# Rescheduling the first-layer loop: line products, high/low splits, edge-key rounds and warm-up matmuls across the tensor, scalar and vector engines

A Trainium2 kernel in raw Bass, reviewed for correctness before it was run.

## The reference

~~~python
import numpy as np
import jax
import jax.numpy as jnp
def _softmax(x, axis=-1):
    return jax.nn.softmax(x, axis=axis)
def _gelu(x):
    return jax.nn.gelu(x, approximate=True)
def _silu(x):
    return jax.nn.silu(x)
def _sigmoid(x):
    return jax.nn.sigmoid(x)
def _layernorm(x, axis=-1, eps=1e-05):
    m = jnp.mean(x, axis=axis, keepdims=True)
    v = jnp.var(x, axis=axis, keepdims=True)
    return (x - m) / jnp.sqrt(v + eps)
def _scatter_add(tgt, idx, src, axis=0):
    return tgt.at[idx].add(src)
def _segment_sum(src, seg, n):
    return jax.ops.segment_sum(src, seg, n)
kernel_name = 'mk_gnn_ffn_d1_gnn_r32_88c1e4'
def setup_inputs(seed: int=0):
    np.random.seed(seed)
    _w = jnp.asarray
    def _rec_inputs():
        import jax
        import jax.numpy as jnp
        _gk = jax.random.key(seed)
        x = -0.0002117 + 1 * jax.random.normal(jax.random.fold_in(_gk, 1), (3125, 256), jnp.float32)
        _s = jax.random.randint(jax.random.fold_in(_gk, 2), (25000,), 0, 3125, jnp.int32)
        _d = jax.random.randint(jax.random.fold_in(_gk, 3), (25000,), 0, 3125, jnp.int32)
        _loop = jnp.arange(3125, dtype=jnp.int32)
        src = jnp.concatenate([_s, _d, _loop])
        dst = jnp.concatenate([_d, _s, _loop])
        _o = jnp.argsort(dst, stable=True)
        src = src[_o]
        dst = dst[_o]
        return (x, src, dst)
    x, src, dst = _rec_inputs()
    def _L0_gnn_setup():
        import jax, jax.numpy as jnp
        import numpy as np
        N_NODES = 3125
        N_EDGES = 100000
        IN_CH = 256
        OUT_CH = 256
        key = jax.random.key(seed)
        k1, k2, k3, k4, k5 = jax.random.split(key, 5)
        x = jax.random.normal(k1, (N_NODES, IN_CH), dtype=jnp.float32)
        src = jax.random.randint(k2, (N_EDGES,), 0, N_NODES, dtype=jnp.int64)
        dst = jax.random.randint(k3, (N_EDGES,), 0, N_NODES, dtype=jnp.int64)
        bound = 1.0 / np.sqrt(IN_CH)
        weight = jax.random.uniform(k4, (IN_CH, OUT_CH), minval=-bound, maxval=bound, dtype=jnp.float32)
        bias = jax.random.uniform(k5, (OUT_CH,), minval=-bound, maxval=bound, dtype=jnp.float32)
        return {'x': x, 'src': src, 'dst': dst, 'weight': weight, 'bias': bias}
    _L0_gnn_all = _L0_gnn_setup()
    _L0_gnn_in = {k: v for k, v in _L0_gnn_all.items() if k in ('weight', 'bias')}
    del _L0_gnn_all
    def _L0_ffn_setup():
        import jax, jax.numpy as jnp
        import numpy as np
        from jax import lax
        key = jax.random.key(seed)
        B, T, I, H = (64, 64, 256, 256)
        ks = jax.random.split(key, 13)
        s = 1.0 / np.sqrt(H)
        def w(k, shape):
            return jax.random.uniform(k, shape, jnp.float32, -s, s)
        return {'x': jax.random.normal(ks[0], (B, T, I), jnp.float32), 'U_i': w(ks[1], (I, H)), 'V_i': w(ks[2], (H, H)), 'b_i': w(ks[3], (H,)), 'U_f': w(ks[4], (I, H)), 'V_f': w(ks[5], (H, H)), 'b_f': w(ks[6], (H,)), 'U_c': w(ks[7], (I, H)), 'V_c': w(ks[8], (H, H)), 'b_c': w(ks[9], (H,)), 'U_o': w(ks[10], (I, H)), 'V_o': w(ks[11], (H, H)), 'b_o': w(ks[12], (H,))}
    _L0_ffn_all = _L0_ffn_setup()
    _L0_ffn_in = {k: v for k, v in _L0_ffn_all.items() if k in ('U_i', 'V_i', 'b_i', 'U_f', 'V_f', 'b_f', 'U_c', 'V_c', 'b_c', 'U_o', 'V_o', 'b_o')}
    del _L0_ffn_all
    return {'x': x, 'src': src, 'dst': dst, 'L0_gnn_weight': _L0_gnn_in['weight'], 'L0_gnn_bias': _L0_gnn_in['bias'], 'L0_ffn_U_i': _L0_ffn_in['U_i'], 'L0_ffn_V_i': _L0_ffn_in['V_i'], 'L0_ffn_b_i': _L0_ffn_in['b_i'], 'L0_ffn_U_f': _L0_ffn_in['U_f'], 'L0_ffn_V_f': _L0_ffn_in['V_f'], 'L0_ffn_b_f': _L0_ffn_in['b_f'], 'L0_ffn_U_c': _L0_ffn_in['U_c'], 'L0_ffn_V_c': _L0_ffn_in['V_c'], 'L0_ffn_b_c': _L0_ffn_in['b_c'], 'L0_ffn_U_o': _L0_ffn_in['U_o'], 'L0_ffn_V_o': _L0_ffn_in['V_o'], 'L0_ffn_b_o': _L0_ffn_in['b_o']}
def reference(x, src, dst, L0_gnn_weight, L0_gnn_bias, L0_ffn_U_i, L0_ffn_V_i, L0_ffn_b_i, L0_ffn_U_f, L0_ffn_V_f, L0_ffn_b_f, L0_ffn_U_c, L0_ffn_V_c, L0_ffn_b_c, L0_ffn_U_o, L0_ffn_V_o, L0_ffn_b_o):
    import jax
    import jax.numpy as jnp
    def _L0_gnn_ref(x, src, dst, weight, bias):
        import jax, jax.numpy as jnp
        import numpy as np
        N_NODES = 3125
        N_EDGES = 100000
        IN_CH = 256
        OUT_CH = 256
        h = jnp.matmul(x, weight) + bias
        agg = jax.ops.segment_sum(h[src], dst, num_segments=N_NODES)
        deg = jax.ops.segment_sum(jnp.ones((src.shape[0],), dtype=h.dtype), dst, num_segments=N_NODES)
        deg = jnp.maximum(deg, 1.0)[:, None]
        return agg / deg
    def _L0_ffn_ref(x, U_i, V_i, b_i, U_f, V_f, b_f, U_c, V_c, b_c, U_o, V_o, b_o):
        import jax, jax.numpy as jnp
        import numpy as np
        from jax import lax
        B, T, _ = x.shape
        H = U_i.shape[1]
        xt = jnp.swapaxes(x, 0, 1)
        xi = xt @ U_i + b_i
        xf = xt @ U_f + b_f
        xg = xt @ U_c + b_c
        xo = xt @ U_o + b_o
        h0 = jnp.zeros((B, H), x.dtype)
        c0 = jnp.zeros((B, H), x.dtype)
        def step(carry, xs):
            h, c = carry
            xi_t, xf_t, xg_t, xo_t = xs
            i_t = jax.nn.sigmoid(xi_t + h @ V_i)
            f_t = jax.nn.sigmoid(xf_t + h @ V_f)
            g_t = jnp.tanh(xg_t + h @ V_c)
            o_t = jax.nn.sigmoid(xo_t + h @ V_o)
            c_new = h * c + i_t * g_t
            h_new = o_t * jnp.tanh(c_new)
            return ((h_new, c_new), h_new)
        (_, _), hs = lax.scan(step, (h0, c0), (xi, xf, xg, xo))
        return jnp.swapaxes(hs, 0, 1)
    x = x + _L0_gnn_ref(_layernorm(x, axis=-1), src, dst, L0_gnn_weight, L0_gnn_bias)
    x = x + _L0_ffn_ref(_layernorm(x, axis=-1)[None], L0_ffn_U_i, L0_ffn_V_i, L0_ffn_b_i, L0_ffn_U_f, L0_ffn_V_f, L0_ffn_b_f, L0_ffn_U_c, L0_ffn_V_c, L0_ffn_b_c, L0_ffn_U_o, L0_ffn_V_o, L0_ffn_b_o)[0]
    return x
_drawn_inputs = setup_inputs
def setup_inputs(seed=0):
    import zlib
    import numpy as np
    out = dict(_drawn_inputs(seed))
    spreads = {}
    factors = {'L0_ffn_V_i': 8.0,
     'L0_ffn_b_i': 22.853,
     'L0_ffn_V_c': 3.851,
     'L0_ffn_b_c': 7.032,
     'L0_ffn_V_o': 8.0,
     'L0_ffn_b_o': 8.0}
    for name, (base, spread) in spreads.items():
        noise = np.random.default_rng([zlib.crc32(name.encode()), seed]).standard_normal(out[name].shape)
        drawn = base * np.exp(spread * noise) if base else spread * noise
        out[name] = jnp.asarray(drawn.astype(out[name].dtype))
    for name, factor in factors.items():
        out[name] = (out[name] * factor).astype(out[name].dtype)
    return out
~~~

## The kernel before

This version passed the check below.

Parts that the change does not touch are left out, as marked.

~~~python
from contextlib import ExitStack
import concourse.bass as bass
from concourse import mybir
F32 = mybir.dt.float32
I32 = mybir.dt.int32
U32 = mybir.dt.uint32
F16 = mybir.dt.float16
ALU = mybir.AluOpType
ACT = mybir.ActivationFunctionType
AX_X = mybir.AxisListType.X
P = 128
EPS = 1e-5
NODE_BLOCK = 125
RUN = 5
WINDOWS = 125
HOT_WINDOWS = 4
STEPS = 25
FIRST_GROUP = 2
HIDDEN = 24
SHARP = 21
FULL = 24
STATE_TOL = 2.0 ** -18
def kernel_body(nc, x, src, dst, dst_src, w_gnn, b_gnn, U_i, V_i, b_i, U_c, V_c, b_c, U_o, V_o, b_o, out):
    N, D = x.shape
    E = src.shape[0]
    H = U_i.shape[1]
    DH = D // P
    HH = H // P
    CHUNKS = N // STEPS
    NB = NODE_BLOCK
    BLOCKS = N // NB
    GROUPS_S = STEPS // RUN
    EDGE_ROWS = 125
    EDGE_COLS = E // EDGE_ROWS
    ROW_PARTS = 5
    ROW_LEN = EDGE_COLS // ROW_PARTS
    WIN_EDGES = P
    NW = GROUPS_S * WINDOWS
    WIN_BATCHES = GROUPS_S
    WIN_ROWS = CHUNKS
    KEYS = RUN * BLOCKS
    OUTS = -(-WINDOWS // HOT_WINDOWS)
    GROUPS = WIN_BATCHES * OUTS
    KEYS_WIDE = GROUPS * HOT_WINDOWS
    LINE = 2 * D + 2
    MT = 3 * HH
    G_RUN = 8
    X_CHUNK = 5
    COLS = [(0, (CHUNKS + 1) // 2), ((CHUNKS + 1) // 2, CHUNKS)]
# ... lines 50 to 53 left out
    NORMS = [(0, 5), (5, 10), (10, 15), (15, 25)]
    B_LOW = 32
    CONSTS, LATER = 4, 6
    assert OUTS * HOT_WINDOWS == P and BLOCKS == NORMS[-1][1]
    SIXTEENTHS = NB // 16 * 16
    SPLIT = [(0, SIXTEENTHS), (SIXTEENTHS, NB)]
    assert EDGE_ROWS == NB
    h_dram = nc.dram_tensor("h_dram", (N, LINE), F16, kind="Internal").ap()
    x1_dram = nc.dram_tensor("x1_dram", (N, D), F32, kind="Internal").ap()
    ORDER_S = [(FIRST_GROUP + g) % GROUPS_S for g in range(GROUPS_S)]
    ORDER = [RUN * s + r for s in ORDER_S for r in range(RUN)]
    with ExitStack() as ctx:
        def sb(name, shape, dt=F32):
            return ctx.enter_context(nc.sbuf_tensor(name, shape, dt))
        def ps(name, shape, dt=F32):
            return ctx.enter_context(nc.psum_tensor(name, shape, dt))
        def sem(name):
            return ctx.enter_context(nc.semaphore(name))
        x_sb = sb("x_sb", [NB, BLOCKS, D])
        COUNTS_AT = 3 * RUN * MT * CHUNKS
        COUNTS_LEN = RUN * BLOCKS * P // 2
# ... lines 75 to 113 left out
        C_START = RUN
        c_st = sb("c_st", [P, RUN + 1, HH, CHUNKS])
        before_c = c_st[:, :, :, :].rearrange("p a m k -> p (a m k)")
        LATE_KEYS = (3, 5)
# ... lines 118 to 141 left out
        RING = 6
        hots = sb("hots", [P, RING, 2, HOT_WINDOWS // 2, P, 2], F16)
        kp = sb("kp", [P, GROUPS, 2, HOT_WINDOWS], F16)
        PART, KEY = 0, 1
# ... lines 146 to 177 left out
        TB = 2
# ... lines 179 to 187 left out
        NEAR_TESTS = 6
# ... lines 189 to 195 left out
        EARLY_SUMS = 8
# ... lines 197 to 204 left out
        KEY_ROUNDS = [(0, 1), (1, 3), LATE_KEYS]
# ... lines 206 to 216 left out
        PLACE_LATE_KEYS, TURN_LATE_KEYS = 100, 106
# ... lines 218 to 338 left out
        DONE = 3 * STEPS - RUN * FIRST_GROUP
        LAST_ROUND = DONE - STEPS
        POST = DONE - HIDDEN
# ... lines 342 to 368 left out
        OUT_ALL = [(step, d) for step in range(STEPS) for d in range(HH)]
        PRODUCTS = [(0, 0), (1, 0), (0, 1)]
        SUM_AFTER = 4
        assert FULL == HIDDEN
        FINISH_AT, NORM_AT, TURN_AT, HIGH_AT, LOW_AT = 36, 55, 53, 54, 63
        GATES_AT, GATES_STEP = 62, 8
        FIRST_LATER = (12, 11, 8)
        FIRST_GATES, FIRST_GATES_STEP, FIRST_TURN_LATER = 99, 4, 3
        LAST_AT = {FINISH_AT: (561, 580, 605, 630), NORM_AT: (575, 587, 622, 632), TURN_AT: (576, 588, 625, 632),
                   HIGH_AT: (577, 588, 625, 637), LOW_AT: (579, 589, 626, 634)}
        PLACES_END = 650
# ... lines 380 to 390 left out
        ROUND = 3.0 * 2.0 ** 22
        PAIRS = 11
        BATCHES = [(TB * b, TB * b + TB) for b in range(PAIRS)] + [(b, b + 1) for b in range(TB * PAIRS, BLOCKS)]
        UNITS = MT // 2
# ... lines 395 to 400 left out
        LAST_GATES = {PAIRS - 1: (580, 582, 584), PAIRS: (593, 595, 597), PAIRS + 1: (629, 630, 631),
                      PAIRS + 2: (640, 641, 642)}
        LAST_GATES_OUT = {PAIRS - 1: (581, 583, 585), PAIRS: (595, 596, 599), PAIRS + 1: (630, 631, 632),
                          PAIRS + 2: (639, 641, PLACES_END)}
        def gates_at(w, out=False):
            last = LAST_GATES_OUT if out else LAST_GATES
            def place(b, j1, u):
# ... lines 408 to 413 left out
        E_SEED, E_PRODUCTS, E_GATE, E_OUT, E_OUT_GATE, E_TANH, E_CELL, E_STATE = 1, 7, 8, 13, 14, 17, 18, 25
        E_LOW = 26
        LATE = 20
        LATE_O = bank[3]
# ... lines 418 to 421 left out
        LATE_PARTS = {20: late_parts(571, 577, 578, 581, 585),
# ... lines 423 to 426 left out
        LOW_PRODUCTS = 634
        BITS_LATE = 520
        BITS_FULL = 638
# ... lines 430 to 438 left out
                        at += FIRST_TURN_LATER
                if w == at:
                    return t
            return 0
        def early_cols(t):
            n = CHUNKS - 1 if ends_round(t) else CHUNKS
            return slice(0, n), slice(CHUNKS - n, CHUNKS)
        def z_by_pool(j):
            return j >= 11 and j % 2 == 1 or j >= 20
        def zs_pool(j):
            return sum(z_by_pool(u) for u in range(j + 1))
        def low_by_dve(t):
            return t >= BLOCKS - 4
        def lows_dve(t):
            return sum(low_by_dve(u) for u in range(t + 1))
        def lows_act(t):
            return t + 1 - lows_dve(t)
        PLACE_KEYS, TURN_KEYS = (4, 8), (5, 11)
        HOTS_FROM, HOTS_LATER = 6, 3
        WARM_TOPS, WARM_FIRST, WARM_EACH = 8, 21, 1
        HOTS_AHEAD = 3
        FIRST_HOTS = OUTS + HOTS_AHEAD
        HOTS_OF = [0] * HOTS_FROM + [2, 2, 1, 2, 1, 1, 1] + [2] * 11 + [0]
        assert len(HOTS_OF) == BLOCKS and sum(HOTS_OF) == OUTS
        def first_hots(j):
            return range(sum(HOTS_OF[:max(0, min(j, BLOCKS))]), sum(HOTS_OF[:max(0, min(j + 1, BLOCKS))]))
        def first_counts(j):
            return first_hots(j - HOTS_LATER)
        def windows_of(k):
            g, i = divmod(k, OUTS)
            return g * WINDOWS + min(HOT_WINDOWS * i, WINDOWS)
        def early_bank(t, m0):
            return LATE_O if t >= LATE and m0 > 0 else ps_early
        def gates_bank(unit):
            return bank[4] if unit >= PAIRS * UNITS and unit < len(BATCHES) * UNITS and unit % 2 == 0 else bank[6]
        def tiles_of(eng, one):
            one(0, 0)
            with eng.Fori(0, (EDGE_COLS - 3) // 2) as i:
                one(i * 2 + 1, 1)
# ... lines 478 to 497 left out
        def _(sp):
# ... lines 499 to 517 left out
            for n, (U, V, b) in enumerate(((U_i, V_i, b_i), (U_c, V_c, b_c), (U_o, V_o, b_o))):
                sp.dma_start(U_sb[:, :, n, :], U.rearrange("(a p) h -> p a h", p=P)).then_inc(weights_in, 16)
                sp.dma_start(V_sb[:, :, n, :], V.rearrange("(a p) h -> p a h", p=P)).then_inc(weights_in, 16)
                with nc.allow_non_contiguous_dma("bias columns"):
                    sp.dma_start(gb[:, n, :], b.rearrange("(a p) -> p a", p=P)).then_inc(weights_in, 16)
            sp.wait_ge(later_set, LATER)
            sp.wait_ge(line_low_act, lows_act(BLOCKS - 1))
            sp.wait_ge(line_low_dve, lows_dve(BLOCKS - 1))
            sp.dma_start(h_dram.rearrange("(j p) f -> p j f", p=NB), line).then_inc(line_stored, 16)
            def store_x1(g):
                ts = slice(RUN * ORDER_S[g], RUN * (ORDER_S[g] + 1))
# ... lines 529 to 539 left out
            def all_out():
                sp.wait_ge(out_done, 16 * len(SPLIT) * len(pieces))
            def general_blocks():
                sp.dma_start(x_sb[:, :, :], x_steps).then_inc(g_in, 16)
# ... lines 544 to 548 left out
                sp.wait_ge(x1_stored, 2 * 16 * GROUPS_S)
                sp.wait_ge(gx_ready, MT * (len(BATCHES) + BLOCKS))
            def outputs():
                sp.dma_start(x_sb[:, :, :], x1_steps).then_inc(x1_back, 16)
                for s in range(GROUPS_S):
                    sp.wait_ge(out_ready, HH * (STEPS + RUN * (s + 1)))
                    store_out(RUN * s, RUN * (s + 1), out_again)
                sp.wait_ge(out_again, 16 * len(SPLIT) * GROUPS_S)
            where_far(sp, general_blocks, None, outputs, all_out)
            all_out()
        @block.gpsimd
        def _(pool):
            later = list(range(FIRST_GROUP, GROUPS_S))
            n_later = len(later)
            nc.gpsimd.iota(row_thr[:, 0:n_later * CHUNKS], pattern=[[RUN, n_later], [STEPS, CHUNKS]],
                           base=RUN * FIRST_GROUP, channel_multiplier=0,
                           allow_small_or_imprecise_dtypes=True).then_inc(iotas, 1)
            nc.gpsimd.iota(row_thr[:, n_later * CHUNKS:NW], pattern=[[RUN, GROUPS_S - n_later], [STEPS, CHUNKS]],
                           base=0, channel_multiplier=0, allow_small_or_imprecise_dtypes=True).then_inc(iotas, 1)
            nc.gpsimd.iota(col_thr[:, 0:n_later], pattern=[[RUN, n_later]], base=RUN * FIRST_GROUP,
                           channel_multiplier=STEPS, allow_small_or_imprecise_dtypes=True).then_inc(iotas, 1)
            nc.gpsimd.iota(col_thr[:, n_later:GROUPS_S], pattern=[[RUN, GROUPS_S - n_later]], base=0,
                           channel_multiplier=STEPS, allow_small_or_imprecise_dtypes=True).then_inc(iotas, 1)
            nc.gpsimd.memset(ones_col[:, :], 1.0).then_inc(col_set, 1)
            nc.gpsimd.memset(hots[:, :, 0, :, KEYS:P, :], 0.0).then_inc(hot_pads, 1)
# ... lines 574 to 578 left out
            nc.gpsimd.iota(iota[:, :, :], pattern=[[1, P], [0, 2]], base=0, channel_multiplier=0,
                           allow_small_or_imprecise_dtypes=True).then_inc(consts, 1)
            nc.gpsimd.memset(ones_row[:, :], 1.0).then_inc(consts, 1)
            pool.wait_ge(consts, 4)
            pool.wait_ge(before_ready, ROW_PARTS)
            nc.gpsimd.memset(late_edges[96:P, :], -1.0).then_inc(late_pads, 1)
            nc.gpsimd.memset(edges_p[96:P, :], -1.0).then_inc(later_set, 1)
            pool.wait_ge(later_set, 1)
            nc.gpsimd.memset(ones16[:, :], 0.0).then_inc(ones_zero, 1)
            pool.wait_ge(ones_zero, 1)
            nc.gpsimd.memset(ones16[0:1, :], 1.0).then_inc(later_set, 1)
            nc.gpsimd.memset(ones16[B_LOW:B_LOW + 1, :], 1.0).then_inc(later_set, 1)
            pool.wait_ge(later_set, 3)
            nc.gpsimd.tensor_scalar(minus_one[:, :], ident[0:NB, 0:NB], -1.0, None, ALU.mult).then_inc(later_set, 1)
            pool.wait_ge(later_set, 4)
            pool.wait_ge(rows_known, 1)
            for b in range(WIN_BATCHES):
# ... lines 596 to 599 left out
            for b in range(WIN_BATCHES):
                pool.wait_ge(starts_known, 1 + [b < b1 for b0, b1 in KEY_ROUNDS].index(True))
                to = win_edges[:, b, :, :] if b < LATE_KEYS[0] else late_win[:, b - LATE_KEYS[0], :, :]
                pool.indirect_dma_start(
# ... lines 604 to 645 left out
            for turn in range(BLOCKS):
                if turn == 3:
                    pool.wait_ge(edges_ps, len(KEY_ROUNDS))
                    nc.gpsimd.memset(c_st[:, :, :, :], 0.0).then_inc(e_start, 1)
                if 3 <= turn < BLOCKS - 1:
# ... lines 651 to 713 left out
        def _(act):
            act.dma_start(w_sb[:, 0:DH * D].rearrange("p (d h) -> p d h", d=DH),
                          w_gnn.rearrange("(a p) h -> p a h", p=P)).then_inc(w_in, 16)
            with nc.allow_non_contiguous_dma("bias to every partition"):
                act.dma_start(w_sb[:, DH * D:(DH + 1) * D], b_gnn.partition_broadcast(P)).then_inc(w_in, 16)
            def deviation(n):
                j0, j1 = NORMS[n]
# ... lines 721 to 723 left out
            def first_norm(j):
                act.wait_ge(rstd_ready, 1 + [j < j1 for j0, j1 in NORMS].index(True))
                if j >= 4:
                    act.wait_ge(zT_ps, j - 3)
                nc.scalar.activation(z[:, j % 4, :], x_sb[:, j, :], ACT.Identity, bias=shift[:, j:j + 1],
                                     scale=rstd[:, j:j + 1]).then_inc(z_ready, 1)
            def copy_keys(n):
                act.wait_ge(edges_ps, n + 1)
                for b in range(*KEY_ROUNDS[n]):
                    slot = 0 if b == 0 else 2 * ((b - 1) % 2)
                    nc.scalar.activation(
                        kp[:, b * OUTS:(b + 1) * OUTS, :, :].rearrange("p k a g -> p a k g"),
                        bank[7][:, slot * P:(slot + 2) * P].rearrange("p (a k g) -> p a k g", a=2, g=HOT_WINDOWS),
                        ACT.Copy).then_inc(keys_ready, 1)
            def line_high(t):
                act.wait_ge(line_ps, t + 1)
                nc.scalar.activation(line[:, t, D:2 * D], bank[t % 2][0:NB, 0:D], ACT.Copy).then_inc(line_hi, 1)
            def line_low(t):
                act.wait_ge(line_left, lows_act(t))
                nc.scalar.activation(line[:, t, 0:D], bank[t % 2][0:NB, 0:D], ACT.Copy).then_inc(line_low_act, 1)
            def counts_out(w):
                group, last, full = out_group(w)
# ... lines 746 to 758 left out
                                     ACT.Copy).then_inc(counted, 1)
            gate_scale = act.alloc_register("gate_scale")
            gx_factor = act.alloc_register("gx_factor")
            act.wait_ge(consts, 1)
            nc.scalar.activation(sd[0:1, 0:1], ones[0:1, 0:1], ACT.Sqrt).then_inc(table_set, 1)
            act.wait_ge(scales_ready, 1)
            nc.scalar.activation(W16[:, 0, :, :], w_sb[:, 0:DH * D].rearrange("p (d h) -> p d h", d=DH), ACT.Copy,
                                 scale=w_scale[:, 0:1]).then_inc(w_hi, 1)
            nc.scalar.activation(b16[:, :], w_sb[0:B_LOW + 1, DH * D:(DH + 1) * D], ACT.Copy,
                                 scale=w_scale[0:B_LOW + 1, 0:1]).then_inc(b_hi, 1)
            deviation(0)
            first_norm(0)
            for j in range(BLOCKS + 3):
                if j == 3:
                    deviation(1)
                if j == 7:
                    deviation(2)
                if j == 13:
                    deviation(3)
                if j + 1 < BLOCKS and not z_by_pool(j + 1):
                    first_norm(j + 1)
                if j < BLOCKS:
                    act.wait_ge(zT_ps, j + 1)
                    if j >= 3:
                        act.wait_ge(line_ps, j - 2)
                    nc.scalar.activation(zT[:, j % 3, 0, :, :],
                                         bank[5 + j % 2][:, 0:DH * NB].rearrange("p (d n) -> p d n", d=DH),
                                         ACT.Copy).then_inc(zT_hi, 1)
                if j in TURN_KEYS:
                    copy_keys(TURN_KEYS.index(j))
                for k in first_counts(j):
                    counts_out(windows_of(k + 1) - 1)
                if 0 <= j - 3 and not low_by_dve(j - 3):
                    line_low(j - 3)
                if 0 <= j - 2 < BLOCKS:
                    line_high(j - 2)
            tile = 0
            def gates_out(at, n):
                nonlocal tile
                if tile == 0:
                    act.wait_ge(gx_scales_ready, 4)
                    act.reg_load(gx_factor, gx_scale[0:1, 0:1].bitcast(I32))
                act.wait_ge(gx_ps, tile // 2 + 1)
                for half in range(2):
                    m = tile % MT
                    nc.scalar.activation(
                        gx[:, at:at + n, m, :],
                        gates_bank(tile // 2)[:, half * TB * NB:half * TB * NB + n * NB].rearrange(
# ... lines 807 to 830 left out
            def early_tanh(t):
# ... lines 832 to 834 left out
                act.wait_ge(e_c, t)
                nc.scalar.activation(tc_w[:, :, of], c_st[:, c_after(t), :, to], ACT.Tanh, scale=0.5).then_inc(e_tc, 1)
            UV_HIGH = (56, 62, 68, 74, 80, 86)
            for w in range(PLACES_END):
# ... lines 839 to 908 left out
            act.wait_ge(bits_set, 1)
            act.wait_ge(gx_ready, MT * len(BATCHES) - 2)
            seed_ig(0, at_gx(HIDDEN + 1))
            gates_out(BLOCKS - 1, 1)
            act.wait_ge(gx_ready, MT * len(BATCHES))
            seed_o(0, at_gx(HIDDEN + 1))
            seed_ig(1, at_gx(HIDDEN + 1))
# ... lines 916 to 940 left out
            def general_blocks():
                for j in range(BLOCKS):
                    general_block(j)
                act.wait_ge(gx_ready, MT * (len(BATCHES) + BLOCKS))
                act.wait_ge(bits_set, 2)
            def run_round(done, starts):
# ... lines 947 to 974 left out
                gates(1, 0, done + STEPS)
            where_far(act, general_blocks, run_round, None)
        @block.tensor
        def _(pe):
            pe.wait_ge(col_set, 1)
            for k in range(ROW_PARTS):
                pe.wait_ge(before_ready, k + 1)
                for b in range(WIN_BATCHES):
                    mm = nc.tensor.matmul(bank[7][0:WIN_ROWS, b:b + 1], before[:, k, b * WIN_ROWS:(b + 1) * WIN_ROWS],
                                          ones_col[0:EDGE_ROWS, 0:1], start=(k + b == 0), stop=(k == ROW_PARTS - 1),
                                          skip_group_check=True)
            mm.then_inc(before_ps, 1)
            def keep_busy(n):
                for _ in range(n):
                    nc.tensor.matmul(bank[3][:, 0:2 * P], iota[:, :, 0], iota[:, :, :].rearrange("p n g -> p (n g)"),
                                     start=True, stop=True)
            def turn_tops(n0, n1, to, times):
                pe.wait_ge(w_max_ready, times)
                for n in range(n0, n1):
                    mm = nc.tensor.transpose(to[0:1, (n - n0) * P:(n - n0 + 1) * P], w_max[:, n:n + 1], ident[:, :])
                mm.then_inc(w_max_turned, 1)
            def spread_tops(n0, n1, to, times):
                pe.wait_ge(w_max_one, times)
                nc.tensor.matmul(to[:, 2 * P:2 * P + n1 - n0], ones_row[:, :], w_one[:, n0:n1], start=True, stop=True
                                 ).then_inc(w_max_all, 1)
            pe.wait_ge(consts, CONSTS)
            pe.wait_ge(hot_pads, 1)
# ... lines 1002 to 1005 left out
            def turn_keys(n):
# ... lines 1007 to 1012 left out
                for b in range(b0, b1):
                    for a in (PART, KEY):
                        mm = nc.tensor.transpose(edges_at(a, b), edge_columns(a, b), ident[:, :])
                mm.then_inc(edges_ps, 1)
            def count(w):
                group, pos, _ = out_group(w)
                if pos == 0:
                    pe.wait_ge(hot_ready, group + 1)
                if pos == 0 and group >= 3:
                    pe.wait_ge(counted, group - 2)
                ring, g = group % RING, pos
                nc.tensor.matmul(ps_count[group % 3][:, pos * KEYS:(pos + 1) * KEYS],
                                 hots[:, ring, 0, g // 2, :, g % 2], hots[:, ring, 1, g // 2, 0:KEYS, g % 2],
                                 start=True, stop=True).then_inc(count_ps, 1)
            def sums(turn, s):
                of = counts[turn // RUN % 2][:, turn % RUN, s, :]
                nc.tensor.matmul(sum_bank(turn)[:, 0:D + 1], of, line[:, s, D:2 * D + 1],
                                 start=(s == 0), stop=False, skip_group_check=True)
                return nc.tensor.matmul(sum_bank(turn)[:, 0:D], of, line[:, s, 0:D],
                                        start=False, stop=(s == BLOCKS - 1), skip_group_check=True)
            for j in range(BLOCKS + 3):
                if j < BLOCKS:
                    if z_by_pool(j):
                        pe.wait_ge(z_pool, zs_pool(j))
                    else:
                        pe.wait_ge(z_ready, j + 1 - zs_pool(j))
                    if j >= 2:
                        pe.wait_ge(zT_ready, j - 1)
                    for d in range(DH):
                        mm = nc.tensor.transpose(bank[5 + j % 2][:, d * NB:(d + 1) * NB],
                                                 z[:, j % 4, d * P:(d + 1) * P], ident[0:NB, 0:NB])
                    mm.then_inc(zT_ps, 1)
                for k in first_counts(j):
                    for w in range(windows_of(k), windows_of(k + 1)):
                        count(w)
                t = j - 2
                if 0 <= t < BLOCKS:
                    pe.wait_ge(zT_ready, t + 1)
                    if t == 0:
                        pe.wait_ge(later_set, 4)
                        pe.wait_ge(w_split, 1)
                        pe.wait_ge(b_split, 1)
                    if t >= 2 and low_by_dve(t - 2):
                        pe.wait_ge(line_low_dve, lows_dve(t - 2))
                    elif t >= 2:
                        pe.wait_ge(line_low_act, lows_act(t - 2))
                    nc.tensor.matmul(bank[t % 2][0:NB, 0:D], ones16[:, :], b16[:, :], start=True, stop=False)
                    parts = [(d, w_part, z_part) for w_part, z_part in PRODUCTS for d in range(DH)]
                    for n, (d, w_part, z_part) in enumerate(parts):
                        mm = nc.tensor.matmul(bank[t % 2][0:NB, 0:D], zT[:, t % 3, z_part, d, :],
                                              W16[:, w_part, d, :], start=False, stop=(n == len(parts) - 1))
                    mm.then_inc(line_ps, 1)
                t = j - 3
                if t >= 0 and not low_by_dve(t):
                    pe.wait_ge(line_hi, t + 1)
                    nc.tensor.matmul(bank[t % 2][0:NB, 0:D], minus_one[:, :], line[:, t, D:2 * D], start=False,
                                     stop=True, skip_group_check=True).then_inc(line_left, 1)
                if j in TURN_KEYS:
                    turn_keys(TURN_KEYS.index(j))
                if j < HOTS_FROM + HOTS_LATER:
                    keep_busy(WARM_EACH)
                if j == BLOCKS + 2:
                    pe.wait_ge(counted, OUTS)
                    pe.wait_ge(keys_ready, KEY_ROUNDS[len(TURN_KEYS) - 1][1])
                    pe.wait_ge(later_set, LATER)
                    pe.wait_ge(line_low_act, lows_act(EARLY_SUMS - 1))
                    pe.wait_ge(line_low_dve, lows_dve(EARLY_SUMS - 1))
                    for s in range(EARLY_SUMS):
                        sums(0, s)
            def turn_z2(t):
                pe.wait_ge(z2_ready, t + 1)
                if t >= 1:
                    pe.wait_ge(z2T_ready, t)
                for d in range(DH):
                    mm = nc.tensor.transpose(ps_zT[:, d * NB:(d + 1) * NB], z2[:, t % 2, d * P:(d + 1) * P],
                                             ident[0:NB, 0:NB])
                mm.then_inc(z2T_ps, 1)
            tile = 0
            def gates_x(n_blocks, buf, turned):
# ... lines 1092 to 1096 left out
                if tile >= 2:
                    pe.wait_ge(gx_ready, tile - (2 if gates_bank(at_unit) is not gates_bank(at_unit - 1) else 0))
                if at_unit == PAIRS * UNITS + 1:
                    pe.wait_ge(counted, GROUPS_S * OUTS)
                at_bank = gates_bank(at_unit)
                for n, (w_part, z_part) in enumerate(PRODUCTS):
# ... lines 1103 to 1112 left out
                tile += 2
                mm.then_inc(gx_ps, 1)
            def early_products(t, m0, m1):
                pe.wait_ge(e_seed, 2 * t - (1 if m0 == 0 else 0))
# ... lines 1117 to 1127 left out
                if not whole_ig:
                    mm.then_inc(e_ps, 1)
            def early_product(to, m0, m1, v_part, h_part):
                for m in range(m0, m1):
                    for d in range(HH):
# ... lines 1133 to 1136 left out
            def early_low():
                pe.wait_ge(e_lo, 1)
                early_product(ps_early, 0, 2 * HH, *PRODUCTS[2]).then_inc(e_ps, 1)
            def set_bits(have=()):
                for q, (c0, c1) in enumerate(COLS):
                    for to, m in ((ps_g[q], 2 * HH), (ps_x[q], HH)):
                        if any(to is b for b in have):
                            continue
                        mm = nc.tensor.matmul(to[:, 0:m * (c1 - c0)], V16[:, 0, 0, 0:P],
                                              V16[:, 0, 0, 0:m * (c1 - c0)], start=True, stop=True)
                mm.then_inc(bits_set, 1)
            for w in range(PLACES_END):
                if w + WINDOWS < NW:
# ... lines 1150 to 1156 left out
                if w == 108:
                    pe.wait_ge(keys_ready, WIN_BATCHES)
                    pe.wait_ge(uv_hi, 6)
                    nc.tensor.matmul(ps_early[:, 0:2 * HH * CHUNKS], V16[:, 0, 0, 0:P],
                                     V16[:, 0, 0, 0:2 * HH * CHUNKS], start=True, stop=True).then_inc(bits_early, 1)
                if w == BITS_LATE:
                    pe.wait_ge(counted, GROUPS_S * OUTS)
                    nc.tensor.matmul(LATE_O[:, 0:HH * CHUNKS], V16[:, 0, 0, 0:P],
                                     V16[:, 0, 0, 0:HH * CHUNKS], start=True, stop=True).then_inc(bits_late, 1)
                if w == BITS_FULL:
                    pe.wait_ge(x1_ready, BLOCKS)
# ... lines 1168 to 1179 left out
                if 0 <= t < BLOCKS and (t > 0 or s >= EARLY_SUMS):
                    if t == 0 and s == EARLY_SUMS:
                        pe.wait_ge(line_low_act, lows_act(BLOCKS - 1))
                        pe.wait_ge(line_low_dve, lows_dve(BLOCKS - 1))
                    if s == 0:
                        if t % RUN == 0:
                            pe.wait_ge(counted, (t // RUN + 1) * OUTS)
                        if t == RUN:
                            pe.wait_ge(pads_set, 1)
# ... lines 1189 to 1191 left out
                    if s == BLOCKS - 1:
                        mm.then_inc(sum_ps, 1)
                t = block_at(w, TURN_AT)
                if t is not None:
                    turn_z2(t)
            pe.wait_ge(covered_ready, 1)
            nc.tensor.matmul(ps_one[0:1, 0:1], covered[:, :], ones[:, 0:1], start=True, stop=True
                             ).then_inc(covered_ps, 1)
            def multiply(q, m0, m1, to, part, last):
                c0, c1 = COLS[q]
                n = c1 - c0
# ... lines 1203 to 1294 left out
        def _(dve):
# ... lines 1296 to 1321 left out
            def largest(n0, n1):
                settle()
                nc.vector.tensor_scalar(w_max[:, n0:n1], w_max[:, n0:n1], 2.0 ** -100, None, ALU.max
                                        ).then_inc(w_max_ready, 1)
            def chunk_stats(j0, j1):
                for j in range(j0, j1):
                    if j % X_CHUNK == 0:
                        dve.wait_ge(x_in[j // X_CHUNK], 16 * len(SPLIT))
                    nc.vector.bn_stats(stats[:, j, :], x_sb[:, j, :]).then_inc(stats_ready, 1)
            def chunk_to_root(n):
# ... lines 1332 to 1354 left out
            def top(n0, n1, of, times):
                dve.wait_ge(w_max_turned, times)
                nc.vector.tensor_reduce(w_one[:, n0:n1], of[0:1, 0:(n1 - n0) * P].rearrange("p (n k) -> p n k", k=P),
                                        AX_X, ALU.max).then_inc(w_max_one, 1)
            def scales(n0, n1, scale_to, of, times):
                dve.wait_ge(w_max_all, times)
# ... lines 1361 to 1378 left out
            def split_weights():
                dve.wait_ge(w_hi, 1)
                nc.vector.scalar_tensor_tensor(out=W16[:, 1, :, :],
                                               in0=w_sb[:, 0:DH * D].rearrange("p (d h) -> p d h", d=DH),
                                               scalar=w_scale[:, 0:1], in1=W16[:, 0, :, :], op0=ALU.mult,
                                               op1=ALU.subtract).then_inc(w_split, 1)
                low = slice(B_LOW, B_LOW + 1)
                dve.wait_ge(b_hi, 1)
                nc.vector.scalar_tensor_tensor(out=b16[low, :], in0=w_sb[low, DH * D:(DH + 1) * D],
                                               scalar=w_scale[low, 0:1], in1=b16[low, :], op0=ALU.mult,
                                               op1=ALU.subtract).then_inc(b_split, 1)
            def window_starts(n):
                b0, b1 = KEY_ROUNDS[n]
# ... lines 1392 to 1402 left out
            def edge_places(n):
# ... lines 1404 to 1416 left out
                nc.vector.scalar_tensor_tensor(out=key, in0=key, scalar=float(STEPS), in1=of_src,
                                               op0=ALU.mult, op1=ALU.add).then_inc(edges_placed, 1)
            def one_hots(k):
                if k % OUTS == 0:
                    dve.wait_ge(keys_ready, k // OUTS + 1)
                if k >= RING:
                    dve.wait_ge(count_ps, windows_of(k - RING + 1))
# ... lines 1424 to 1431 left out
            dve.wait_ge(before_ps, 1)
            nc.vector.tensor_scalar(row_i, rows_ps, 1.0, 0.0, ALU.subtract, ALU.max).then_inc(rows_known, 1)
            counted_op(nc.vector.tensor_scalar(row_f, rows_ps, 1.0, 0.0, ALU.subtract, ALU.max))
            largest(0, 1)
# ... lines 1436 to 1446 left out
            def zT_low(t):
                dve.wait_ge(zT_hi, t + 1)
                nc.vector.tensor_tensor(zT[:, t % 3, 1, :, :],
                                        bank[5 + t % 2][:, 0:DH * NB].rearrange("p (d n) -> p d n", d=DH),
                                        zT[:, t % 3, 0, :, :], ALU.subtract).then_inc(zT_ready, 1)
            def line_low(t):
                dve.wait_ge(line_hi, t + 1)
                nc.vector.tensor_tensor(line[:, t, 0:D], bank[t % 2][0:NB, 0:D], line[:, t, D:2 * D],
                                        ALU.subtract).then_inc(line_low_dve, 1)
            def uv_extreme(n, w):
                if n == 1:
                    dve.wait_ge(weights_in, 16 * 9)
                extreme(n, w[:, :, :, :].rearrange("p d n h -> p (d n h)"))
            for j in range(BLOCKS + 3):
                if j < BLOCKS:
                    zT_low(j)
                if j >= 3 and low_by_dve(j - 3):
                    line_low(j - 3)
                if j == 0:
                    chunk_stats(7, 10)
                if j == 1:
                    window_starts(1)
                    chunk_to_root(1)
                if j == 2:
                    chunk_deviation(1)
                    window_starts(2)
                if j == 3:
                    chunk_stats(10, 13)
                if j in PLACE_KEYS:
                    edge_places(PLACE_KEYS.index(j))
                if j == 5:
                    chunk_stats(13, 15)
                    chunk_to_root(2)
                if j == 7:
                    chunk_deviation(2)
                if 9 <= j < 12:
                    chunk_stats(15 + 3 * (j - 9), 18 + 3 * (j - 9))
                if j == 12:
                    chunk_stats(24, 25)
                    chunk_to_root(3)
                if j == 13:
                    chunk_deviation(3)
                for k in first_hots(j):
                    one_hots(k)
                if j == 16:
                    uv_extreme(1, U_sb)
            for k in range(OUTS, FIRST_HOTS):
                one_hots(k)
            def finish(j, turn):
                if turn == 0:
                    dve.wait_ge(scales_ready, 1)
                dve.wait_ge(sum_ps, turn + 1)
                number = sum_bank(turn)[0:NB, D:D + 1]
                link(nc.vector.tensor_scalar(inv[:, :], number, 1.0, w_scale[0:NB, 0:1], ALU.max, ALU.mult))
                link(nc.vector.reciprocal(inv[:, :], inv[:, :]))
                nc.vector.scalar_tensor_tensor(out=x_sb[:, j, :], in0=sum_bank(turn)[0:NB, 0:D], scalar=inv[:, 0:1],
                                               in1=x_sb[:, j, :], op0=ALU.mult, op1=ALU.add).then_inc(x1_ready, 1)
                dve.wait_ge(x1_ready, turn + 1)
                link(nc.vector.bn_stats(stats[:, j, :], x_sb[:, j, :]))
# ... lines 1506 to 1518 left out
            def count_covered():
                def key_test(to, value, op):
                    link(nc.vector.tensor_scalar(to.rearrange("p (k g) -> p k g", g=HOT_WINDOWS), kp[:, :, KEY, :],
                                                 value, None, op))
# ... lines 1523 to 1555 left out
            def early_exact(t):
# ... lines 1557 to 1564 left out
                dve.wait_ge(e_h, t - SHARP + 2)
                nc.vector.tensor_tensor(h16[:, 1, :, :], to, h16[:, 0, :, :], ALU.subtract).then_inc(e_lo, 1)
            UV_LOW = {69: 0, 74: 1, 79: 2, 128: 3, 152: 4, 165: 5}
            for w in range(PLACES_END):
# ... lines 1569 to 1607 left out
            def cell(q, turn, c, c0, c1):
                dve.wait_ge(ig_ready[q], turn)
                nc.vector.scalar_tensor_tensor(out=c_st[:, c, :, c0:c1], in0=hc[:, q, :, 0:c1 - c0], scalar=0.5,
                                               in1=ig[:, q, :, 0:c1 - c0], op0=ALU.mult, op1=ALU.add
                                               ).then_inc(c_ready[q], 1)
            def state(q, to, n):
                return nc.vector.scalar_tensor_tensor(out=to, in0=gate[:, q, 2 * HH:MT, 0:n], scalar=1.0,
                                                      in1=tc[:, q, :, 0:n], op0=ALU.add, op1=ALU.mult)
# ... lines 1616 to 1789 left out
_INS = ['x', 'src', 'dst', 'L0_gnn_weight', 'L0_gnn_bias', 'L0_ffn_U_i', 'L0_ffn_V_i', 'L0_ffn_b_i',
        'L0_ffn_U_c', 'L0_ffn_V_c', 'L0_ffn_b_c', 'L0_ffn_U_o', 'L0_ffn_V_o', 'L0_ffn_b_o']
def kernel(**inputs):
# ... lines 1793 to 1798 left out
    for name in _INS:
        a = _np.ascontiguousarray(inputs[name])
        arrays[f"in_{name}_dram"] = a
        args.append(nc.dram_tensor(f"in_{name}_dram", a.shape, _mybir.dt.from_np(a.dtype), kind="ExternalInput").ap())
        if name == "dst":
            a = _np.ascontiguousarray(_np.stack([inputs["dst"], inputs["src"]], axis=1))
            arrays["in_dst_src_dram"] = a
            args.append(nc.dram_tensor("in_dst_src_dram", a.shape, _mybir.dt.from_np(a.dtype),
                                       kind="ExternalInput").ap())
    args.append(nc.dram_tensor("out_0_dram", inputs["x"].shape, _mybir.dt.float32, kind="ExternalOutput").ap())
# ... lines 1809 to 1812 left out
~~~

## The change

The change moves the second round of edge keys later (`PLACE_KEYS` to 13, `TURN_KEYS` to 16). From turn `CATCH_UP` on it runs each block's line products one turn earlier, so the loop over blocks needs `BLOCKS + 2` turns instead of `BLOCKS + 3`. Every second low half after that point goes to the vector engine, to relieve the scalar engine and drop the subtracting matmul for those blocks. Extra warm-up matmuls fill tensor-engine idle time, and the one-hot and statistics work is spread anew over the turns.

~~~diff
--- before.py
+++ after.py
@@ -447,22 +447,28 @@
             return j >= 11 and j % 2 == 1 or j >= 20
         def zs_pool(j):
             return sum(z_by_pool(u) for u in range(j + 1))
         def low_by_dve(t):
-            return t >= BLOCKS - 4
+            return t >= CATCH_UP and t % 2 == 0 or t >= BLOCKS - 4
         def lows_dve(t):
             return sum(low_by_dve(u) for u in range(t + 1))
         def lows_act(t):
             return t + 1 - lows_dve(t)
-        PLACE_KEYS, TURN_KEYS = (4, 8), (5, 11)
+        PLACE_KEYS, TURN_KEYS = (4, 13), (5, 16)
         HOTS_FROM, HOTS_LATER = 6, 3
-        WARM_TOPS, WARM_FIRST, WARM_EACH = 8, 21, 1
+        WARM_TOPS, WARM_FIRST, WARM_EACH, WARM_KEYS, WARM_END = 8, 21, 1, 8, 17
         HOTS_AHEAD = 3
         FIRST_HOTS = OUTS + HOTS_AHEAD
-        HOTS_OF = [0] * HOTS_FROM + [2, 2, 1, 2, 1, 1, 1] + [2] * 11 + [0]
+        HOTS_OF = [0] * HOTS_FROM + [2, 2, 2, 2, 1, 1, 2, 0] + [2] * 10 + [0]
         assert len(HOTS_OF) == BLOCKS and sum(HOTS_OF) == OUTS
         def first_hots(j):
             return range(sum(HOTS_OF[:max(0, min(j, BLOCKS))]), sum(HOTS_OF[:max(0, min(j + 1, BLOCKS))]))
+        CATCH_UP = PLACE_KEYS[1] + 1
+        LINES_END = BLOCKS + 2
+        def lines_at(j):
+            if j < CATCH_UP:
+                return range(max(0, j - 2), max(0, j - 1))
+            return range(j - 2 if j == CATCH_UP else j - 1, min(j, BLOCKS))
         def first_counts(j):
             return first_hots(j - HOTS_LATER)
         def windows_of(k):
             g, i = divmod(k, OUTS)
@@ -767,14 +773,14 @@
             nc.scalar.activation(b16[:, :], w_sb[0:B_LOW + 1, DH * D:(DH + 1) * D], ACT.Copy,
                                  scale=w_scale[0:B_LOW + 1, 0:1]).then_inc(b_hi, 1)
             deviation(0)
             first_norm(0)
-            for j in range(BLOCKS + 3):
+            for j in range(LINES_END):
                 if j == 3:
                     deviation(1)
                 if j == 7:
                     deviation(2)
-                if j == 13:
+                if j == 12:
                     deviation(3)
                 if j + 1 < BLOCKS and not z_by_pool(j + 1):
                     first_norm(j + 1)
                 if j < BLOCKS:
@@ -787,12 +793,13 @@
                 if j in TURN_KEYS:
                     copy_keys(TURN_KEYS.index(j))
                 for k in first_counts(j):
                     counts_out(windows_of(k + 1) - 1)
-                if 0 <= j - 3 and not low_by_dve(j - 3):
-                    line_low(j - 3)
-                if 0 <= j - 2 < BLOCKS:
-                    line_high(j - 2)
+                for t in lines_at(j - 1):
+                    if not low_by_dve(t):
+                        line_low(t)
+                for t in lines_at(j):
+                    line_high(t)
             tile = 0
             def gates_out(at, n):
                 nonlocal tile
                 if tile == 0:
@@ -983,11 +990,11 @@
                     mm = nc.tensor.matmul(bank[7][0:WIN_ROWS, b:b + 1], before[:, k, b * WIN_ROWS:(b + 1) * WIN_ROWS],
                                           ones_col[0:EDGE_ROWS, 0:1], start=(k + b == 0), stop=(k == ROW_PARTS - 1),
                                           skip_group_check=True)
             mm.then_inc(before_ps, 1)
-            def keep_busy(n):
+            def keep_busy(n, to=bank[3][:, 0:2 * P]):
                 for _ in range(n):
-                    nc.tensor.matmul(bank[3][:, 0:2 * P], iota[:, :, 0], iota[:, :, :].rearrange("p n g -> p (n g)"),
+                    nc.tensor.matmul(to, iota[:, :, 0], iota[:, :, :].rearrange("p n g -> p (n g)"),
                                      start=True, stop=True)
             def turn_tops(n0, n1, to, times):
                 pe.wait_ge(w_max_ready, times)
                 for n in range(n0, n1):
@@ -1029,50 +1036,60 @@
                 nc.tensor.matmul(sum_bank(turn)[:, 0:D + 1], of, line[:, s, D:2 * D + 1],
                                  start=(s == 0), stop=False, skip_group_check=True)
                 return nc.tensor.matmul(sum_bank(turn)[:, 0:D], of, line[:, s, 0:D],
                                         start=False, stop=(s == BLOCKS - 1), skip_group_check=True)
-            for j in range(BLOCKS + 3):
+            def take_high(t):
+                pe.wait_ge(line_hi, t + 1)
+                nc.tensor.matmul(bank[t % 2][0:NB, 0:D], minus_one[:, :], line[:, t, D:2 * D], start=False,
+                                 stop=True, skip_group_check=True).then_inc(line_left, 1)
+            def line_products(t):
+                pe.wait_ge(zT_ready, t + 1)
+                if t == 0:
+                    pe.wait_ge(later_set, 4)
+                    pe.wait_ge(w_split, 1)
+                    pe.wait_ge(b_split, 1)
+                if t >= 2 and low_by_dve(t - 2):
+                    pe.wait_ge(line_low_dve, lows_dve(t - 2))
+                elif t >= 2:
+                    pe.wait_ge(line_low_act, lows_act(t - 2))
+                nc.tensor.matmul(bank[t % 2][0:NB, 0:D], ones16[:, :], b16[:, :], start=True, stop=False)
+                parts = [(d, w_part, z_part) for w_part, z_part in PRODUCTS for d in range(DH)]
+                for n, (d, w_part, z_part) in enumerate(parts):
+                    mm = nc.tensor.matmul(bank[t % 2][0:NB, 0:D], zT[:, t % 3, z_part, d, :],
+                                          W16[:, w_part, d, :], start=False, stop=(n == len(parts) - 1))
+                mm.then_inc(line_ps, 1)
+            for j in range(LINES_END):
                 if j < BLOCKS:
+                    if j >= 2:
+                        pe.wait_ge(zT_ready, j - 1)
+                    if HOTS_FROM + HOTS_LATER <= j < WARM_END:
+                        keep_busy(2 * WARM_EACH, bank[5 + j % 2][:, 2 * P:4 * P])
                     if z_by_pool(j):
                         pe.wait_ge(z_pool, zs_pool(j))
                     else:
                         pe.wait_ge(z_ready, j + 1 - zs_pool(j))
-                    if j >= 2:
-                        pe.wait_ge(zT_ready, j - 1)
                     for d in range(DH):
                         mm = nc.tensor.transpose(bank[5 + j % 2][:, d * NB:(d + 1) * NB],
                                                  z[:, j % 4, d * P:(d + 1) * P], ident[0:NB, 0:NB])
                     mm.then_inc(zT_ps, 1)
                 for k in first_counts(j):
                     for w in range(windows_of(k), windows_of(k + 1)):
                         count(w)
-                t = j - 2
-                if 0 <= t < BLOCKS:
-                    pe.wait_ge(zT_ready, t + 1)
-                    if t == 0:
-                        pe.wait_ge(later_set, 4)
-                        pe.wait_ge(w_split, 1)
-                        pe.wait_ge(b_split, 1)
-                    if t >= 2 and low_by_dve(t - 2):
-                        pe.wait_ge(line_low_dve, lows_dve(t - 2))
-                    elif t >= 2:
-                        pe.wait_ge(line_low_act, lows_act(t - 2))
-                    nc.tensor.matmul(bank[t % 2][0:NB, 0:D], ones16[:, :], b16[:, :], start=True, stop=False)
-                    parts = [(d, w_part, z_part) for w_part, z_part in PRODUCTS for d in range(DH)]
-                    for n, (d, w_part, z_part) in enumerate(parts):
-                        mm = nc.tensor.matmul(bank[t % 2][0:NB, 0:D], zT[:, t % 3, z_part, d, :],
-                                              W16[:, w_part, d, :], start=False, stop=(n == len(parts) - 1))
-                    mm.then_inc(line_ps, 1)
-                t = j - 3
-                if t >= 0 and not low_by_dve(t):
-                    pe.wait_ge(line_hi, t + 1)
-                    nc.tensor.matmul(bank[t % 2][0:NB, 0:D], minus_one[:, :], line[:, t, D:2 * D], start=False,
-                                     stop=True, skip_group_check=True).then_inc(line_left, 1)
+                for n, t in enumerate(lines_at(j)):
+                    line_products(t)
+                    if n == 0:
+                        for before_t in lines_at(j - 1):
+                            if not low_by_dve(before_t):
+                                take_high(before_t)
+                if not lines_at(j):
+                    for before_t in lines_at(j - 1):
+                        if not low_by_dve(before_t):
+                            take_high(before_t)
                 if j in TURN_KEYS:
                     turn_keys(TURN_KEYS.index(j))
                 if j < HOTS_FROM + HOTS_LATER:
-                    keep_busy(WARM_EACH)
-                if j == BLOCKS + 2:
+                    keep_busy(WARM_KEYS if j == PLACE_KEYS[0] else WARM_EACH)
+                if j == LINES_END - 1:
                     pe.wait_ge(counted, OUTS)
                     pe.wait_ge(keys_ready, KEY_ROUNDS[len(TURN_KEYS) - 1][1])
                     pe.wait_ge(later_set, LATER)
                     pe.wait_ge(line_low_act, lows_act(EARLY_SUMS - 1))
@@ -1456,13 +1473,14 @@
             def uv_extreme(n, w):
                 if n == 1:
                     dve.wait_ge(weights_in, 16 * 9)
                 extreme(n, w[:, :, :, :].rearrange("p d n h -> p (d n h)"))
-            for j in range(BLOCKS + 3):
+            for j in range(LINES_END):
                 if j < BLOCKS:
                     zT_low(j)
-                if j >= 3 and low_by_dve(j - 3):
-                    line_low(j - 3)
+                for t in lines_at(j - 1):
+                    if low_by_dve(t):
+                        line_low(t)
                 if j == 0:
                     chunk_stats(7, 10)
                 if j == 1:
                     window_starts(1)
@@ -1478,20 +1496,22 @@
                     chunk_stats(13, 15)
                     chunk_to_root(2)
                 if j == 7:
                     chunk_deviation(2)
-                if 9 <= j < 12:
-                    chunk_stats(15 + 3 * (j - 9), 18 + 3 * (j - 9))
-                if j == 12:
+                if 8 <= j < 11:
+                    chunk_stats(15 + 3 * (j - 8), 18 + 3 * (j - 8))
+                if j == 11:
                     chunk_stats(24, 25)
                     chunk_to_root(3)
-                if j == 13:
+                if j == 12:
                     chunk_deviation(3)
                 for k in first_hots(j):
                     one_hots(k)
                 if j == 16:
                     uv_extreme(1, U_sb)
-            for k in range(OUTS, FIRST_HOTS):
+                if j == BLOCKS:
+                    one_hots(OUTS)
+            for k in range(OUTS + 1, FIRST_HOTS):
                 one_hots(k)
             def finish(j, turn):
                 if turn == 0:
                     dve.wait_ge(scales_ready, 1)
~~~

## The check

The check is the build for the chip, then a run in the instruction-level simulator with its race detector on. The run must end, and the outputs must be finite and agree with the reference within bounds. The ways it can end:

A. it passes
B. a data race: two accesses to the same memory (SBUF, PSUM or DRAM) that nothing orders, a PSUM bank conflict among them
C. a semaphore race: a wait that different increments can meet, or an increment or clear that is not ordered with a wait and can change what the wait sees
D. deadlock or hang: instructions wait on each other for ever, whether the build finds the cycle, the simulator stops, or the run times out
E. NaN or inf turns up in an output or on the way
F. wrong values: finite, but they differ from the reference by more than the check allows
G. a read of memory that was never written or still holds another tile's data, or an access out of bounds
H. the build refuses the kernel: no space, an operand or instruction that the hardware rules do not allow, or a check of the builder such as low-precision accumulation
I. the chip stops the program with an error

## The review, before the run

Constants: `BLOCKS` = 25, `OUTS` = 32, `CATCH_UP` = 14, `LINES_END` = 27. `lines_at` gives {j-2} for j = 2..13, {12, 13} at j = 14, {j-1} for j = 15..25, and nothing at j = 26. Every block 0..24 appears exactly once. `low_by_dve` holds for 14, 16, 18, 20 and 21..24. `HOTS_OF` has 25 entries that sum to 32, so its assertion holds.

**Line banks (`bank[t % 2]`), the riskiest area.** Block t occupies bank t % 2 through four steps:
- The tensor engine runs `line_products(t)`.
- The scalar engine runs `line_high(t)`.
- For a block whose low half is on the scalar engine, the tensor engine runs `take_high(t)`, which increments `line_left`.
- The scalar engine runs `line_low(t)`, which waits `line_left >= lows_act(t)`.

`line_products(t)` may reuse the bank only after the low half of t-2, by `pe.wait_ge(line_low_act, lows_act(t - 2))`.

Steady state before the catch-up, turn j ≤ 13: `line_products(j-2)` needs low(j-4). `take_high(j-4)` was issued in turn j-1, so this is safe.

Turn 14: `line_products(12)` needs low(10), whose `take_high(10)` ran in turn 13. Then n = 0 issues `take_high(11)`, since `lines_at(13)` = {11}. `line_products(13)` needs low(11), which that call enables. Safe. At the end of turn 14, `line_left` can reach 12, for blocks 0..11.

Turn 15: `lines_at(15)` = {14}. The loop calls `line_products(14)` first, and only afterwards `take_high` for `lines_at(14)` = {12, 13}. `line_products(14)` tests `low_by_dve(12)`, which is false because 12 < 14. It therefore waits `line_low_act >= lows_act(12)` = 13.

The 13th increment is `line_low(12)` on the scalar engine in its turn 15, which waits `line_left >= 13`. The 13th `line_left` increment is `take_high(12)`, which stands behind `line_products(14)` in the tensor engine's own program.

The tensor engine waits for the scalar engine, and the scalar engine waits for an instruction queued behind the tensor engine's wait. The Trainium skill's page "TensorE: Matmul & The Clock Gate" says matmuls stay in program order and only weight loads are pulled ahead, so nothing breaks the cycle. The vector engine cannot help, since low(12) is not assigned to it.

From turn 16 on the order would be sound: `line_products(j-1)` needs low(j-3), and any `take_high(j-3)` belongs to turn j-1. Only the double turn leaves `take_high(12)` one product too late.

**Other places checked:**
- `zT[:, j % 3]`: the scalar engine still waits `line_ps >= j - 2`, and products run at the same turn or earlier. Safe.
- `keep_busy` into `bank[5 + j % 2][:, 2 * P:4 * P]`: the wait `zT_ready >= j - 1` now precedes it. Both the scalar and vector reads of block j-2 in that bank are finished, so there is no bank conflict.
- Warm-ups into `bank[3]` end at j = 8, before the first counts at j = 9.
- One-hot ring: `one_hots(6)` and `one_hots(7)` at turn 9 wait for groups 0 and 1, counted in tensor turn 9. `one_hots(12)` and `one_hots(13)` at turn 14 wait for groups 6 and 7, counted in turn 12. Safe.
- Statistics: `chunk_to_root(3)` at 11 and `chunk_deviation(3)` at 12 match the scalar engine's `deviation(3)` at 12. Blocks 15..24 are covered, 3 × 3 + 1.
- `line_low_dve` counts: the vector engine handles dve blocks in increasing order, so `lows_dve(t)` matches.
- Numerics: direct subtraction on the vector engine is the form already used for blocks 21..24. Shapes and dtypes are unchanged.

The place that deserves least trust is the order of `line_products(t)` and `take_high(before_t)` in the turn after `CATCH_UP`.

Chances: A 3%, B 1%, C 1%, D 93%, E 0.5%, F 0.5%, G 0.5%, H 0.5%, I 0%.

Forecast: D

## The result

The version deadlocked.

~~~text
DeadlockException: Deadlock detected!
simulate(): machine quiescent with 47 timeline(s) still parked — deadlock:
  core 0 I-16821: parked on SemWait { wait: SyncWait { sync_type: semaphore, id: 163, ant_name: Some("zT_hi"), wait_mode: sem_ge_imm, wait_value: Some(17), wait_reg: None }, receive_overhead_ns: 7 }
  core 0 I-16823: parked on DeviceAcquire { device: Engine { engine: DVE, component: WAIT_STAGE }, role: OTHER, parts: DeviceParts { mask: 65535, mode: 0 } }
  core 0 I-16825: parked on DeviceAcquire { device: Engine { engine: DVE, component: WAIT_STAGE }, role: OTHER, parts: DeviceParts { mask: 65535, mode: 0 } }
  core 0 I-16827: parked on DeviceAcquire { device: Engine { engine: DVE, component: WAIT_STAGE }, role: OTHER, parts: DeviceParts { mask: 65535, mode: 0 } }
  core 0 I-16829: parked on DeviceAcquire { device: Engine { engine: DVE, component: WAIT_STAGE }, role: OTHER, parts: DeviceParts { mask: 65535, mode: 0 } }
  core 0 I-16831: parked on DeviceAcquire { device: Engine { engine: DVE, component: WAIT_STAGE }, role: OTHER, parts: DeviceParts { mask: 65535, mode: 0 } }
  core 0 I-16833: parked on DeviceAcquire { device: Engine { engine: DVE, component: WAIT_STAGE }, role: OTHER, parts: DeviceParts { mask: 65535, mode: 0 } }
  core 0 I-16835: parked on DeviceAcquire { device: Engine { engine: DVE, component: WAIT_STAGE }, role: OTHER, parts: DeviceParts { mask: 65535, mode: 0 } }
  core 0 I-16837: parked on DeviceAcquire { device: Engine { engine: DVE, component: WAIT_STAGE }, role: OTHER, parts: DeviceParts { mask: 65535, mode: 0 } }
  core 0 I-16845: parked on DeviceAcquire { device: Engine { engine: DVE, component: ISSUE_QUEUE }, role: OTHER, parts: DeviceParts { mask: 65535, mode: 0 } }
  core 0 I-256: parked on SemWait { wait: SyncWait { sync_type: semaphore, id: 162, ant_name: Some("zT_ps"), wait_mode: sem_ge_imm, wait_value: Some(17), wait_reg: None }, receive_overhead_ns: 35 }
  core 0 I-258: parked on DeviceAcquire { device: Engine { engine: Pool, component: WAIT_STAGE }, role: OTHER, parts: DeviceParts { mask: 65535, mode: 0 } }
  core 0 I-3130: parked on SemWait { wait: SyncWait { sync_type: semaphore, id: 167, ant_name: Some("line_left"), wait_mode: sem_ge_imm, wait_value: Some(13), wait_reg: None }, receive_overhead_ns: 8 }
  core 0 I-3132: parked on DeviceAcquire { device: Engine { engine: Activation, component: WAIT_STAGE }, role: OTHER, parts: DeviceParts { mask: 65535, mode: 0 } }
  core 0 I-3134: parked on DeviceAcquire { device: Engine { engine: Ac
~~~

## The repair

A later version passed the same check. Against the failing version:

~~~diff
--- before.py
+++ after.py
@@ -1068,28 +1068,27 @@
                     else:
                         pe.wait_ge(z_ready, j + 1 - zs_pool(j))
                     for d in range(DH):
                         mm = nc.tensor.transpose(bank[5 + j % 2][:, d * NB:(d + 1) * NB],
                                                  z[:, j % 4, d * P:(d + 1) * P], ident[0:NB, 0:NB])
                     mm.then_inc(zT_ps, 1)
                 for k in first_counts(j):
                     for w in range(windows_of(k), windows_of(k + 1)):
                         count(w)
-                for n, t in enumerate(lines_at(j)):
+                lines = list(lines_at(j))
+                ahead = 0 if j == CATCH_UP + 1 else 1
+                for t in lines[:ahead]:
                     line_products(t)
-                    if n == 0:
-                        for before_t in lines_at(j - 1):
-                            if not low_by_dve(before_t):
-                                take_high(before_t)
-                if not lines_at(j):
-                    for before_t in lines_at(j - 1):
-                        if not low_by_dve(before_t):
-                            take_high(before_t)
+                for t in lines_at(j - 1):
+                    if not low_by_dve(t):
+                        take_high(t)
+                for t in lines[ahead:]:
+                    line_products(t)
                 if j in TURN_KEYS:
                     turn_keys(TURN_KEYS.index(j))
                 if j < HOTS_FROM + HOTS_LATER:
                     keep_busy(WARM_KEYS if j == PLACE_KEYS[0] else WARM_EACH)
                 if j == LINES_END - 1:
                     pe.wait_ge(counted, OUTS)
                     pe.wait_ge(keys_ready, KEY_ROUNDS[len(TURN_KEYS) - 1][1])
                     pe.wait_ge(later_set, LATER)
                     pe.wait_ge(line_low_act, lows_act(EARLY_SUMS - 1))
~~~

## Why

**The order in the tensor program.** The fault is the order of two calls in the new loop:

`for n, t in enumerate(lines_at(j)):`
`    line_products(t)`
`    if n == 0:` … `take_high(before_t)`

`line_products(t)` reuses `bank[t % 2]`. When the low half of t-2 belongs to the scalar engine, it first executes `pe.wait_ge(line_low_act, lows_act(t - 2))`. The low half of t-2 in turn needs `take_high(t - 2)`. So `take_high(t - 2)` must stand in the tensor program before `line_products(t)`.

With `CATCH_UP` = 14, `lines_at(13)` is {11}, `lines_at(14)` is {12, 13} and `lines_at(15)` is {14}.

- Turn 14 issues `line_products(12)`, `take_high(11)`, `line_products(13)`. After it, blocks 0..11 have had their `take_high`, so `line_left` reaches 12.
- Turn 15 issues `line_products(14)` first, then `take_high(12)` and `take_high(13)`.

`low_by_dve(12)` is false, since `t >= CATCH_UP and t % 2 == 0` needs t ≥ 14. So in turn 15 the wait in `line_products(14)` is `line_low_act >= lows_act(12)` = 13. This wait comes earlier in the tensor program than `take_high(12)`.

**The cycle.** The scalar engine reaches `line_low(12)` in its turn 15, through `for t in lines_at(j - 1)`. It waits `line_left >= lows_act(12)` = 13. The holder of that thirteenth increment is `take_high(12)`, which is queued behind the tensor engine's wait. The holder of the thirteenth `line_low_act` is the parked `line_low(12)`. Each engine waits for the other.

**The message agrees.**
- The wait on `line_left` for 13 can only be `line_low(12)`: among the blocks the scalar engine handles, only t = 12 gives `lows_act(t)` = 13.
- The scalar engine made `zT_hi` for block 15 earlier in turn 15, so that count is 16. The vector engine then stands at `zT_low(16)`, waiting `zT_hi` for 17.
- The tensor engine transposed block 15 before it stalled, so `zT_ps` is 16. The Pool wait for 17 is a follower; its line is in the part left out.
- The many `WAIT_STAGE` entries and the `ISSUE_QUEUE` entry are work queued behind these.

**Why the old loop ran.** There, turn j issued the products of j-2 and then the `take_high` of j-3. The product of j-2 needed the low half of j-4, and its `take_high` was in turn j-1. The double turn puts blocks 12 and 13 in one turn and leaves both their `take_high` calls to the next. There the first product needs the older of the two.

**The repair.** The deciding line is `ahead = 0 if j == CATCH_UP + 1 else 1`. In turn 15, `lines[:ahead]` is empty, so `take_high(12)` and `take_high(13)` run before `line_products(14)`. Their wait, `line_hi` up to 14, is met by `line_high(12)` and `line_high(13)` in the scalar engine's turn 14. The cycle is gone, so this is a cure and does not merely silence the check.

In every other turn `ahead` is 1, which gives the same order as before. The merging of the `if not lines_at(j)` branch into one loop over `lines_at(j - 1)` changes nothing in that order. The new key turns matter to the fault just in that `PLACE_KEYS` sets `CATCH_UP`; `HOTS_OF`, the warm-up matmuls and the statistics turns have nothing to do with it. The repair leaves them alone and passes.

**Not settled.** The printed message is cut off before any tensor entry, so the tensor engine's parked wait follows from the code and not from the text.

## On a chip

Yes, it would hang on a chip too: the tensor and scalar engines each wait on a semaphore that only the other's later instruction raises. This rests on the code's waits and on the Trainium skill's page "Debugging Trainium Hangs", which names an unsatisfiable set of semaphore waits as a cause of kernel hangs. The kernel was not run on a chip.

## The review in hindsight

The review was right, in both letter and mechanism. The deciding step was to write out `lines_at` for turns 13, 14 and 15 and then lay the tensor calls of turn 15 in order: "The loop calls `line_products(14)` first, and only afterwards `take_high` for `lines_at(14)` = {12, 13}."

With `lows_act(12)` = 13 on both sides, it named the exact wait that the tool later printed, `line_left` for 13. It also checked the other turns separately and found those up to 14 and those from 16 on sound. Those are the turns in which the repair keeps the old order.

The phrase "Only the double turn leaves `take_high(12)` one product too late" names turn 14, where the delay arises; the stall itself is in turn 15, as the review's closing sentence about the turn after `CATCH_UP` says.

## What to carry to other kernels

When a software pipeline changes its depth part-way, write out the in-order program of each engine for the turn of the change and for the one after it. The steady state on either side can be sound while the transition puts a wait ahead of the instruction that feeds it. For a bank reused every two blocks, check that each step on the product's own engine that lets the old block leave stands before the wait that guards the product taking the bank again. Compare the exact semaphore value waited for with the increments already issued at that point, and trace each missing one to the instruction that makes it.
